# A change to a kernel

A Trainium2 kernel in Tile. Each change is traced through the code before it is run; then its result is given, and at the end why.

## The inputs

From the reference program:

~~~python
kernel_name = 'mk_xattn_ffn_d1_seqx_r2_9b4629'
~~~

The reference program's inputs, by name, type and shape:

~~~text
x: float32 [8, 1024, 512]
ctx_768: float32 [8, 64, 384]
L0_xattn_Wq: float32 [512, 512]
L0_xattn_Wk: float32 [384, 512]
L0_xattn_Wv: float32 [384, 512]
L0_xattn_Wo: float32 [512, 512]
L0_xattn_bo: float32 [512]
L0_ffn_w_gate: float32 [2048, 512]
L0_ffn_w_up: float32 [2048, 512]
L0_ffn_w_down: float32 [512, 2048]
~~~

## The kernel

This version passes the check below. Parts that the changes do not touch are left out, as marked.

~~~python
from contextlib import ExitStack
import concourse.bass as bass
import concourse.tile as tile
from concourse import mybir
from concourse.bass import ts
from concourse.masks import make_identity
from concourse._compat import with_exitstack
F32 = mybir.dt.float32
BF16 = mybir.dt.bfloat16
U16 = mybir.dt.uint16
FP8 = mybir.dt.float8e4
AF = mybir.ActivationFunctionType
ALU = mybir.AluOpType
AX = mybir.AxisListType
PSUM = bass.MemoryType.PSUM
ET = mybir.EngineType
ALL = {ET.PE, ET.Activation, ET.DVE, ET.Pool, ET.SP}
P = 128
HEADS = 8
EPS = 1e-5
CLIP = 1e-5
MAGIC = 12582912.0
# ... lines 23 to 37 left out
):
    nc = tc.nc
    B, S, D = x.shape
    L, C = context.shape[1:]
    FF = w_gate.shape[0]
    ND = D // P
    NC = C // P
    NF = FF // P
    NS = FF // 512
    BL = B * L
    NT = S // P
    NQ = NT // 2
    NU = B * NT
    LEAD = 6
    HALF = FF // 2
    assert D == 512 and L * 2 == P and D == HEADS * 64 and BL == 512
    const = ctx.enter_context(tc.tile_pool(name="const", bufs=1))
    apool = ctx.enter_context(tc.tile_pool(name="apool", bufs=1))
    small = ctx.enter_context(tc.tile_pool(name="small", bufs=4))
    fpool = ctx.enter_context(tc.tile_pool(name="fpool", bufs=2))
    psum = ctx.enter_context(tc.tile_pool(name="psum", bufs=1, space=PSUM))
    ctx.enter_context(tc.manual_schedule(engines=ALL))
    rounds = {"product": [6, 7], "bank": [0, 1, 2, 3, 4, 5], "x": [6], "z": [7], "y": [7]}
    def next_bank(kind, name):
        n = rounds[kind].pop(0)
        rounds[kind].append(n)
        return psum.tile([P, 512], F32, tag=f"bank_{n}", name=name)
    def product(name):
        return next_bank("product", name)
    def bank(name):
        return next_bank("bank", name)
    def transposed(name):
        return bank(name).rearrange("p (n m) -> p n m", n=ND)
    ident = const.tile([P, P], F32, name="ident")
    make_identity(nc, ident)
    six = const.tile([P, 2, P], F32, name="p_sum_6")
    magic = const.tile([P, 1], F32, name="magic")
    nc.vector.memset(magic, MAGIC)
    minus_magic = const.tile([P, 1], F32, name="minus_magic")
    nc.vector.memset(minus_magic, -MAGIC)
    neg_half = const.tile([P, 1], F32, name="neg_half")
    nc.gpsimd.memset(neg_half, -0.5)
    wq_t = const.tile([P, ND, D], F32, name="wq_t")
    wo_sb = const.tile([P, ND, D], F32, name="wo_sb")
    bo_sb = const.tile([P, D], F32, name="bo_sb")
    k_t = const.tile([P, ND, BL], F32, name="k_t")
    v_t = const.tile([P, ND, BL], F32, name="v_t")
    wg_t = const.tile([P, NF, ND // 2, P], U16, name="wg_t")
    arena = const.tile([P, 2 * ND * FF], BF16, name="arena")
    wu_t = arena[:, : ND * FF // 2].bitcast(U16).rearrange("p (n c f) -> p n c f", n=NF, c=ND // 2)
    wd_t = arena[:, ND * FF // 2 :][:, : ND * FF // 2].bitcast(U16)
    wd_t = wd_t.rearrange("p (f d) -> p f d", f=NF // 2)
    sums_room = arena[:, ND * FF :].bitcast(F32).rearrange("p (i n) -> p i n", n=2 * P)
    p_sums = [sums_room[:, i].rearrange("p (c t) -> p c t", c=2) for i in range(4)] + [six]
    value_sums = [
        [sums_room[:, ts(2 + 3 * i + j, 2)] for j in range(3)] for i in range(2)
    ]
    def every_other(pairs, e):
        return pairs.bitcast(FP8).rearrange("p (m e) -> p e m", e=2)[:, e]
    def in_chunks(whole):
        return whole.rearrange("q (c p e) -> q c e p", p=P, e=2)
    def as_chunks(row):
        return row.rearrange("q (c e p) -> q c e p", p=P, e=2)
    score_rooms = [const.tile([P, ND, 512], F32, name=f"score_w_{i}") for i in range(3)]
    value_rooms = [const.tile([P, ND, D], F32, name=f"value_w_{i}") for i in range(3)]
    x_room = const.tile([P, 12 * D], F32, name="x_room")
    ones = x_room[:, 10 * D :][:, :P]
    nc.vector.memset(ones, 1.0)
    ln_room = const.tile([P, 4 * D], F32, name="ln_room")
    room = const.tile([P, 6 * D * 2], F32, name="room")
# ... lines 108 to 113 left out
    LATE = NU - 10
# ... lines 115 to 117 left out
    w_step = const.tile([P, 3], F32, name="w_step")
    w_scale = const.tile([P, 3], F32, name="w_scale")
    x_in = x.rearrange("b (p q r) d -> b q p r d", p=P, q=NQ)
    x_out = out.rearrange("b (p q r) d -> b q p r d", p=P, q=NQ)
    x_tiles = {}
    def load_x(pair):
        t = x_room[:, ts(pair % 6, 2 * D)].rearrange("p (r d) -> p r d", r=2)
        nc.sync.dma_start(out=t, in_=x_in[pair // NQ, pair % NQ])
        x_tiles[pair] = t
    def x_tile(i):
        return x_tiles[i // 2][:, i % 2, :]
    at = 0
    def early(*shape):
        nonlocal at
        n = 2 * shape[0] * shape[1]
        t = arena[:, at : at + n].bitcast(F32).rearrange("p (n d) -> p n d", n=shape[0])
        at += n
        return t
# ... lines 136 to 140 left out
    def transpose_context(c):
        held["context", c] = pt = transposed(f"ctx_tp_{c}")
        for k in range(NC):
            n, d = (0, k) if c == NC else (1 + k, c)
            nc.tensor.transpose(pt[:, k, :], ctx_sb[:, n, ts(d, P)], ident)
    def copy_context(c, copy):
        frm = held["context", c][:, :NC, :]
        if c == NC:
            copy(ctx_t[:, :, : 2 * L], frm)
        else:
            copy(ctx_t[:, c, 2 * L :], frm.rearrange("p n m -> p (n m)"))
    early_cols, late_cols = slice(0, 2 * L), slice(2 * L, BL)
    def project_context(w_sb, j, cols, name):
        pm = bank(f"{name}_{j}")[:, : cols.stop - cols.start]
        for c in range(NC):
            nc.tensor.matmul(
                pm, lhsT=w_sb[:, c, ts(j, P)], rhs=ctx_t[:, c, cols],
                start=(c == 0), stop=(c == NC - 1),
            )
        held[name, j] = pm
    def copy_projected(to, j, cols, name, copy):
        copy(to[:, j, cols], held[name, j])
    def transpose_wq(j):
        held["wq", j] = pt = transposed(f"wq_tp_{j}")
        for n in range(ND):
            nc.tensor.transpose(pt[:, n, :], wq_sb[:, n, ts(j, P)], ident)
    def centre_wq(j):
        row = held["wq", j].rearrange("p n m -> p (n m)")
        st = small.tile([P, 6], F32, tag="st", name=f"st_wq_{j}")
        nc.vector.bn_stats(st, row)
        mv = small.tile([P, 2], F32, tag="mv", name=f"mv_wq_{j}", bufs=8)
        nc.vector.bn_aggr(mv, st)
        nc.vector.tensor_scalar(wq_t[:, j, :], row, mv[:, 0:1], None, ALU.subtract)
    score_w, value_w = {}, {}
    held = {}
    def score_products(two, c):
        for b in (2 * two, 2 * two + 1):
            score_w[b] = score_rooms[b % 3]
        pm = [bank(f"score_ps_{two}_{c}_{h}") for h in range(2)]
        for j in range(ND):
            for h in range(2):
                rows = slice(64 * h, 64 * h + 64)
                nc.tensor.matmul(
                    pm[h][:, ts(j, P)], lhsT=wq_t[rows, j, ts(c, P)],
                    rhs=k_t[rows, j, ts(two, 2 * L)], start=True, stop=True,
                )
        held["score", c] = pm
    def score_copies(two, c, h, copy):
        frm = held["score", c][h].rearrange("p (j b l) -> p b j l", j=ND, b=2)
        for b in range(2):
            to = score_w[2 * two + b][:, c, :].rearrange("p (j h l) -> p h j l", j=ND, h=2)
            copy(to[:, h], frm[:, b])
    def value_products(two, j):
        for b in (2 * two, 2 * two + 1):
            value_w[b] = value_rooms[b % 3]
        pm = [bank(f"value_ps_{two}_{j}_{h}") for h in range(2)]
        for h in range(2):
            rows = slice(64 * h, 64 * h + 64)
            nc.tensor.matmul(
                pm[h], lhsT=v_t[rows, j, ts(two, 2 * L)], rhs=wo_sb[rows, j, :],
                start=True, stop=True,
            )
        held["value", j] = pm
    def value_copies(two, j, h, copy):
        for b in range(2):
            to = value_w[2 * two + b][64 * h : 64 * h + 64, j, :]
            frm = held["value", j][h][64 * b : 64 * b + 64, :]
            if j == 0 and h == 0:
                nc.vector.tensor_tensor(to, frm, bo_sb[64 * b : 64 * b + 64, :], ALU.add)
            else:
                copy(to, frm)
    def norm_stats(src, name, gain):
        mv = mean_var(src, name)
        return mv, inverse_std(mv, name, gain)
    def mean_var(src, name):
        st = small.tile([P, 6], F32, tag="st", name=f"st_{name}")
        nc.vector.bn_stats(st, src)
        mv = small.tile([P, 2], F32, tag="mv", name=f"mv_{name}", bufs=8)
        nc.vector.bn_aggr(mv, st)
        return mv
    def inverse_std(mv, name, gain):
        ve = small.tile([P, 1], F32, tag="ve", name=f"ve_{name}")
        nc.gpsimd.tensor_scalar(ve, mv[:, 1:2], EPS, gain, ALU.add, ALU.mult)
        rs = small.tile([P, 1], F32, tag="rs", name=f"rs_{name}", bufs=8)
        nc.gpsimd.tensor_tensor(rs, ve, neg_half, ALU.pow)
        return rs
    def act_scale(am, steps, name, dq=None):
        step = small.tile([P, 1], F32, tag="step", name=f"step_{name}")
        nc.vector.tensor_scalar(step, am, CLIP, 1.0 / 127.0, ALU.max, ALU.mult)
        scale = small.tile([P, 1], F32, tag="scale", name=f"scale_{name}")
        nc.vector.reciprocal(scale, step)
        if dq is None:
            dq = small.tile([P, 2], F32, tag="dq", name=f"dq_{name}")
        n = steps.shape[1]
        nc.vector.tensor_scalar(dq[:, :n], steps, step, None, ALU.mult)
        return scale, dq
    def split(src, name):
        halves = apool.tile([P, 2, D], U16, tag=f"{name[0]}2", name=f"split_{name}")
        nc.gpsimd.tensor_copy(halves, src.bitcast(U16).rearrange("p (d h) -> p h d", h=2))
        halves_t = apool.tile([P, 2 * ND, P], U16, tag=f"{name[0]}2_t", name=f"split_t_{name}")
        nc.sync.dma_start_transpose(out=halves_t, in_=halves.rearrange("p h d -> p (h d)"))
        return halves_t
    def join(copy, halves_t, name):
        whole = apool.tile(
            [P, ND, P], F32, tag=f"{name[0]}_t", name=f"{name[0]}_t_{name}", bufs=1 + (name[0] == "p")
        )
        copy(
            whole.rearrange("p c t -> p (c t)").bitcast(U16).rearrange("p (m h) -> p h m", h=2),
            halves_t.rearrange("p (h c) t -> p h (c t)", h=2),
        )
        return whole
    class Attention:
        def __init__(self, i):
            self.i, self.b, self.name = i, i // NT, f"a{i}"
        def transpose_x(self):
            self.x = x_tile(self.i)
            self.pt = transposed(f"x_tp_{self.name}")
            for c in range(ND):
                nc.tensor.transpose(self.pt[:, c, :], self.x[:, ts(c, P)], ident)
        def copy_x(self):
            self.x_t = apool.tile([P, ND, P], F32, tag="x_t", name=f"x_t_{self.name}")
            nc.scalar.copy(self.x_t, self.pt)
        def split_x(self):
            self.x = x_tile(self.i)
            self.x2_t = split(self.x, f"x_{self.name}")
        def join_x(self):
            self.x_t = join(nc.scalar.copy, self.x2_t, f"x_{self.name}")
        def split_p(self):
            self.p2_t = split(self.p.rearrange("p h l -> p (h l)"), f"p_{self.name}")
        def join_p(self):
            self.p_t = join(nc.gpsimd.tensor_copy, self.p2_t, f"p_{self.name}")
        def stats(self):
            _, self.rs = norm_stats(x_tile(self.i), self.name, 64.0)
        def scores(self, chunks):
            if chunks[0] == 0:
                self.pm = product(f"scores_{self.name}")
            for c in chunks:
                nc.tensor.matmul(
                    self.pm, lhsT=self.x_t[:, c, :], rhs=score_w[self.b][:, c, :],
                    start=(c == 0), stop=(c == ND - 1),
                )
        def softmax(self, between):
            self.less_maximum()
            self.exponentials()
            between()
            self.sums()
            self.probabilities()
        def less_maximum(self):
            pm = self.pm.rearrange("p (h l) -> p h l", h=HEADS)
            mx = small.tile([P, HEADS], F32, tag="mx", name=f"mx_{self.name}")
            nc.vector.tensor_reduce(mx, pm, AX.X, ALU.max)
            self.p = apool.tile([P, HEADS, L], F32, tag="p", name=f"p_{self.name}", bufs=2)
            nc.vector.tensor_tensor(
                self.p, pm, mx.unsqueeze(2).to_broadcast([P, HEADS, L]), ALU.subtract
            )
        def exponentials(self):
            nc.scalar.activation(self.p, self.p, AF.Exp, scale=self.rs)
        def sums(self):
            sm = small.tile([P, HEADS], F32, tag="sm", name=f"sm_{self.name}")
            nc.vector.tensor_reduce(sm, self.p, AX.X, ALU.add)
            self.rc = small.tile([P, HEADS], F32, tag="rc", name=f"rc_{self.name}")
            nc.vector.reciprocal(self.rc, sm)
        def probabilities(self):
            rc = self.rc.unsqueeze(2).to_broadcast([P, HEADS, L])
            nc.gpsimd.tensor_tensor(self.p, self.p, rc, ALU.mult)
        def transpose_p(self):
            self.pt = transposed(f"p_tp_{self.name}")
            p = self.p.rearrange("p h l -> p (h l)")
            for j in range(ND):
                nc.tensor.transpose(self.pt[:, j, :], p[:, ts(j, P)], ident)
        def copy_p(self):
            self.p_t = apool.tile([P, ND, P], F32, tag="p_t", name=f"p_t_{self.name}", bufs=2)
            nc.scalar.copy(self.p_t, self.pt)
        def output(self, chunks):
            if chunks[0] == 0:
                self.pm = product(f"attn_{self.name}")
            for j in chunks:
                nc.tensor.matmul(
                    self.pm, lhsT=self.p_t[:, j, :], rhs=value_w[self.b][:, j, :],
                    start=(j == 0), stop=(j == ND - 1),
                )
        def residual(self):
            nc.vector.tensor_tensor(self.x, self.pm, self.x, ALU.add)
    def block(b, i, j):
        return value_w[b][:, ts(i, 2), ts(j, 2 * P)]
    def value_sum(b, i):
        s6, s1, s7 = value_sums[b % 2]
        if i == 0:
            nc.gpsimd.tensor_tensor(s6, block(b, 0, 0), block(b, 0, 1), ALU.add)
        elif i == 1:
            nc.gpsimd.tensor_tensor(block(b, 0, 1), block(b, 0, 1), block(b, 1, 1), ALU.subtract)
        elif i == 2:
            nc.gpsimd.tensor_tensor(s1, block(b, 1, 1), s6, ALU.subtract)
        else:
            nc.vector.scalar_tensor_tensor(s7, s1, -1.0, block(b, 1, 0), ALU.mult, ALU.subtract)
    class Pair:
        def __init__(self, i):
            self.tiles = att[2 * i], att[2 * i + 1]
            self.b, self.name, self.banks = self.tiles[0].b, f"pair{i}", {}
        def p(self, t, i):
            return self.tiles[t].p_t[:, ts(i, 2), :]
        def sum(self, i):
            p11, p12, p21, p22 = (self.p(t, i) for t in range(2) for i in range(2))
            a, b, op = (
                (p11, p21, ALU.subtract), (p11, p22, ALU.add), (p11, p12, ALU.add),
                (p22, p12, ALU.subtract), (p21, p22, ALU.add),
            )[i]
            nc.gpsimd.tensor_tensor(p_sums[i], a, b, op)
        def product(self, which):
            s6, s1, s7 = value_sums[self.b % 2]
            p, w, first = {
                "x1": (self.p(0, 0), block(self.b, 0, 1), True),
                "x2": (p_sums[1], s1, False),
                "x3": (self.p(1, 1), s7, False),
                "x4": (p_sums[3], block(self.b, 1, 0), False),
                "z1": (p_sums[0], block(self.b, 0, 0), True),
                "z2": (p_sums[4], s6, False),
                "y": (p_sums[2], block(self.b, 1, 1), True),
            }[which]
            if first:
                self.banks[which[0]] = next_bank(which[0], f"{which[0]}_{self.name}")
            pm = self.banks[which[0]][:, : 2 * P]
            for c in range(2):
                nc.tensor.matmul(
                    pm, lhsT=p[:, c, :], rhs=w[:, c, :], start=first and c == 0,
                    stop=c == 1, skip_group_check=not first,
                )
            t, n, op = {
                "x1": (0, 1, ALU.add), "x2": (1, 1, ALU.add), "x3": (1, 0, ALU.subtract),
                "x4": (0, 0, ALU.subtract), "z1": (1, 0, ALU.subtract), "z2": (1, 1, ALU.add),
                "y": (0, 1, ALU.add),
            }[which]
            to = self.tiles[t].x[:, ts(n, 2 * P)]
            return lambda: nc.vector.tensor_tensor(to, to, pm, op)
    class FeedForward:
        def __init__(self, i):
            self.i, self.name = i, f"f{i}"
            self.last = i == NU - 1
        def stats(self):
            self.x = x_tile(self.i)
            self.mv, self.rs = norm_stats(self.x, self.name, 1.0)
        def normalise(self):
            self.ln = ln_room[:, ts(self.i % 2, D)]
            nc.vector.tensor_scalar(
                self.ln, self.x, self.mv[:, 0:1], self.rs, ALU.subtract, ALU.mult
            )
        def scale_x(self):
            am = small.tile([P, 1], F32, tag="am", name=f"am_x_{self.name}")
            nc.vector.tensor_reduce(am, self.ln, AX.X, ALU.max, apply_absolute_value=True)
            late = late_dq[:, ts(self.i % 8, 2)] if self.i >= LATE else None
            self.scale, self.dq = act_scale(am, w_step[:, 0:2], f"x_{self.name}", late)
        def quantise_x(self):
            self.round_x()
            self.shrink_x()
            self.turn_x()
        def round_x(self):
            nc.scalar.activation(self.ln, self.ln, AF.Identity, bias=magic, scale=self.scale)
        def shrink_x(self):
            self.xq = fpool.tile([P, D], BF16, tag="xq", name=f"xq_{self.name}", bufs=1)
            nc.gpsimd.tensor_scalar(
                as_chunks(self.xq), in_chunks(self.ln), -MAGIC, 1.0, ALU.add, ALU.mult
            )
        def turn_x(self):
            if self.i >= LATE:
                self.xq_t = late_xq_t[:, ts(self.i % 8, ND), :]
            else:
                self.xq_t = fpool.tile([P, ND, P], BF16, tag="xq_t", name=f"xq_t_{self.name}")
            nc.sync.dma_start_transpose(out=self.xq_t, in_=self.xq)
        def gate_up(self, s):
            if s == 0:
                self.h, self.ps = [], {}
                n = 4 if self.last else 2
                self.am = small.tile([P, n], F32, tag="am_h", name=f"am_h_{self.name}")
            if s % 2 == 0:
                self.h.append(h_rooms[(2 * self.i + s // 2) % 3])
            pg = bank(f"g_{self.name}_{s}")
            pu = bank(f"u_{self.name}_{s}")
            for ps, w_t in ((pg, wg_t), (pu, wu_t)):
                for c in range(ND):
                    rhs = w_t[:, ts(s, 4), c // 2, :].bitcast(FP8)
                    nc.tensor.matmul(
                        ps, lhsT=self.xq_t[:, c, :],
                        rhs=rhs.rearrange("p n (f e) -> p n e f", e=2)[:, :, c % 2],
                        start=(c == 0), stop=(c == ND - 1),
                    )
            self.ps[s] = pg, pu
        def intermediate(self, s):
            self.gated(s)
            self.largest(s)
        def gated(self, s):
            pg, pu = self.ps[s]
            h = self.h[s // 2]
            sg = ln_room[:, 2 * D + s % 2 * D :][:, :D]
            nc.scalar.activation(sg, pg, AF.Silu, scale=self.dq[:, 0:1])
            nc.vector.scalar_tensor_tensor(
                h[:, ts(s % 2, 512)], pu, self.dq[:, 1:2], sg, ALU.mult, ALU.mult
            )
        def largest(self, s):
            h = self.h[s // 2]
            if self.last:
                part = h[:, ts(s % 2, 512)]
                nc.vector.tensor_reduce(
                    self.am[:, s : s + 1], part, AX.X, ALU.max, apply_absolute_value=True
                )
            elif s % 2 == 1:
                nc.vector.tensor_reduce(
                    self.am[:, s // 2 : s // 2 + 1], h, AX.X, ALU.max, apply_absolute_value=True
                )
        def scale_h(self):
            am = small.tile([P, 1], F32, tag="am", name=f"am_{self.name}")
            nc.vector.tensor_reduce(am, self.am, AX.X, ALU.max)
            self.scale, self.dq = act_scale(am, w_step[:, 2:3], f"h_{self.name}")
        def quantise_h(self):
            self.hq_t = hq_t_rooms[self.i % 2]
            for i in range(2):
                h = self.h[i]
                nc.scalar.activation(h, h, AF.Identity, bias=magic, scale=self.scale)
                hq = hq_rooms[i]
                nc.gpsimd.tensor_scalar(
                    as_chunks(hq), in_chunks(h), -MAGIC, 1.0, ALU.add, ALU.mult
                )
                nc.sync.dma_start_transpose(out=self.hq_t[:, ts(i, NF // 2), :], in_=hq)
        def output(self):
            pm = product(f"down_{self.name}")
            for f in range(NF):
                nc.tensor.matmul(
                    pm, lhsT=self.hq_t[:, f, :], rhs=every_other(wd_t[:, f // 2, :], f % 2),
                    start=(f == 0), stop=(f == NF - 1),
                )
            nc.vector.scalar_tensor_tensor(
                self.x, pm, self.dq[:, 0:1], self.x, ALU.mult, ALU.add
            )
            pair = self.i // 2
            if self.i == NU - 2:
                nc.sync.dma_start(out=x_out[pair // NQ, pair % NQ][:, 0, :], in_=self.x)
            elif self.i % 2 == 1:
                nc.sync.dma_start(out=x_out[pair // NQ, pair % NQ], in_=x_tiles[pair])
        def quantise_h_last(self):
            self.hq_t = last_hq_t
            h = self.h[0]
            for q in range(2):
                nc.scalar.activation(
                    h[:, ts(q, 512)], h[:, ts(q, 512)], AF.Identity, bias=magic, scale=self.scale
                )
            nc.vector.tensor_scalar(self.h[1], self.h[1], self.scale, MAGIC, ALU.mult, ALU.add)
            nc.vector.tensor_scalar(
                as_chunks(hq_rooms[1]), in_chunks(self.h[1]), -MAGIC, 1.0, ALU.add, ALU.mult
            )
            for q in range(2):
                nc.gpsimd.tensor_scalar(
                    as_chunks(hq_rooms[0][:, ts(q, 512)]), in_chunks(h[:, ts(q, 512)]),
                    -MAGIC, 1.0, ALU.add, ALU.mult,
                )
            for i in (1, 0):
                nc.sync.dma_start_transpose(
                    out=self.hq_t[:, ts(i, NF // 2), :], in_=hq_rooms[i]
                )
# ... lines 498 to 521 left out
    def load_chunk(n):
        i, c = divmod(n, 4)
        w = weights[i][0]
        t = spare[places[i][c]]
        if i < 2:
            nc.sync.dma_start(
                out=t.rearrange("p (n d) -> p n d", d=D),
                in_=w[ts(c, 4 * P), :].rearrange("(n p) d -> p n d", p=P),
            )
        else:
            nc.sync.dma_start(out=t, in_=w[ts(c, P), :])
        chunks[i, c] = t
    sums = [small.tile([P, 4], F32, tag=f"wsum_{i}", name=f"wsum_{i}", bufs=1) for i in range(3)]
    unused = arena[:, 6 * NC * D :][:, :2048]
    def chunk_sum(n, on_scalar):
        i, c = divmod(n, 4)
        t, to = chunks[i, c], sums[i][:, c : c + 1]
        if on_scalar:
            nc.scalar.activation(unused, t, AF.Abs, accum_out=to)
        else:
            nc.vector.tensor_reduce(to, t, AX.X, ALU.add, apply_absolute_value=True)
    def weight_total(i):
        held["total", i] = small.tile([P, 1], F32, tag="wtot", name=f"wtot_{i}")
        nc.vector.tensor_reduce(held["total", i], sums[i], AX.X, ALU.add)
    def spread_total(i):
        held["mean", i] = pm = product(f"wtot_ps_{i}")
        nc.tensor.matmul(pm[:, 0:1], lhsT=ones, rhs=held["total", i], start=True, stop=True)
    def weight_scale(i):
        nc.vector.tensor_scalar(
            w_step[:, i : i + 1], held["mean", i][:, 0:1], 1.0 / (FF * D), CLIP, ALU.mult, ALU.max
        )
        nc.vector.reciprocal(w_scale[:, i : i + 1], w_step[:, i : i + 1])
    rounded_by = {}
    def part(n):
        return chunks[n // 8, n % 8 // 2][:, ts(n % 2, 1024)]
    def round_half(n, where):
        scale = w_scale[:, n // 8 : n // 8 + 1]
        rounded_by[n] = where
        if where == "a":
            nc.scalar.activation(part(n), part(n), AF.Identity, bias=magic, scale=scale)
        else:
            engine = nc.vector if where == "v" else nc.gpsimd
            engine.tensor_scalar(part(n), part(n), scale, MAGIC, ALU.mult, ALU.add)
    def shrink_half(n):
        tag = ("x2", "p2", "x2_t", "p2_t")[n % 4]
        held["half", n] = wq = apool.tile([P, 2 * D], BF16, tag=tag, name=f"wq_{n}")
        if rounded_by[n] == "a":
            nc.gpsimd.tensor_scalar(wq, part(n), -MAGIC, 1.0, ALU.add, ALU.mult)
        else:
            held["half", n] = signs = wq[:, :D].bitcast(FP8)
            nc.scalar.activation(signs, part(n), AF.Sign, bias=minus_magic, saturate=False)
    def clip_half(n):
        wq = held["half", n]
        clipped = apool.tile([P, 2 * D], FP8, tag="clipped", name=f"clipped_{n}", bufs=2)
        held["half", n] = clipped
        nc.vector.tensor_scalar(clipped, wq, -1.0, 1.0, ALU.max, ALU.min, saturate=False)
    def turn_half(n):
        i, c, g = n // 8, n % 8 // 2, n % 2
        w_t = weights[i][1]
        if i < 2:
            to = w_t[:, 4 * c + 2 * g :][:, :2].rearrange("p n c f -> p (n c) f")
        else:
            to = w_t[:, ts(g, 4), ts(c, P)]
        nc.sync.dma_start_transpose(out=to, in_=held["half", n].bitcast(U16))
    att = [Attention(i) for i in range(NU)]
    ffn = [FeedForward(i) for i in range(NU)]
    both = list(range(ND // 2)), list(range(ND // 2, ND))
    every = list(range(ND))
# ... lines 590 to 599 left out
    copies = {"a": nc.scalar.copy, "v": nc.vector.tensor_copy}
    def ffn_stats(part):
        f = ffn[0]
        if part == "a":
            f.x = x_tile(0)
            f.mv = mean_var(f.x, f.name)
        elif part == "b":
            f.rs = inverse_std(f.mv, f.name, 1.0)
        elif part == "c":
            f.normalise()
            f.scale_x()
        else:
            {"d": f.round_x, "e": f.shrink_x, "f": f.turn_x}[part]()
    def keep(table, i, value):
        table[i] = value
# ... lines 615 to 658 left out
    order = """
        load.0 load.1 load.2 load.6 load_x.0 load.3 chunk.0 chunk.1 chunk.2 chunk.3 context.3
        load.4 load.5 copy_context.3.v load_x.1 chunk.4 k.2 k.0 copy_k.2.v k.1 copy_k.0.a k.3
        copy_k.1.v wq.1 copy_k.3.v wq.2 centre_wq.1 wq.3 context.1 context.2 copy_context.1.a
        context.0 centre_wq.2 copy_context.2.a transpose_x.0 copy_context.0.a copy_x.0
        centre_wq.3 wq.0 chunk.5 chunk.6 chunk.7 mean_var.0 load_x.2 v.1 centre_wq.0 v.0
        inverse_std.0 copy_v.1.a v.3 sum.0.a v_late.1 copy_v.3.v mean_var.1 copy_v.0.v
        inverse_std.1 score.3 sum.1.v score.1 score_copies.3.a k_late.0 score_copies.1.a
        score_copies.3.v sum.2.a score_copies.1.v copy_v_late.1.v copy_k_late.0.v score.0
        sum.3.a score.2 score_copies.0.v k_late.3 score_copies.2.v score_copies.2.a total.0
        score_copies.0.a spread.0 v_late.2 copy_k_late.3.a scale.0 round.0.v round.5.a
        round.6.g value.3 mean_var.3 round.4.g shrink.0 round.2.v v_late.3 inverse_std.3
        value_copies.3.a turn.0 value_copies.3.v round.3.a value.0 mean_var.2 sum.4.a scores.0
        value_copies.0.v inverse_std.2 copy_v_late.2.v sum.5.a round.1.v copy_v_late.3.v
        transpose_x.1 maximum.0 sum.6.a v.2 k_late.1 copy_v.2.a sum.7.v exp.0 v_late.0
        copy_x.1 value_copies.0.a scores.1 sums.0 shrink.1 total.1 copy_v_late.0.v
        probabilities.0 mean_var.5 shrink.2 turn.1 copy_k_late.1.v inverse_std.5 round.7.a
        mean_var.4 turn.2 transpose_p.0 transpose_x.2 shrink.3 maximum.1 value.2 copy_p.0
        chunk.8 copy_x.2 inverse_std.4 chunk.9 spread.1 value.1 clip.3 shrink.4 scale.1 turn.3
        scores.2 value_copies.2.a value_copies.1.v round.13.g turn.4 exp.1 shrink.5
        value_copies.2.v value_copies.1.a round.9.g clip.5 shrink.6 transpose_x.3 sums.1
        round.14.g turn.5 attend.0 copy_x.3 maximum.2 probabilities.1 round.12.a turn.6
        round.8.g sum.9.v exp.2 shrink.7 round.15.a scores.3 round.10.g shrink.8 clip.7
        chunk.10 sums.2 round.11.g turn.7 shrink.9 residual.0 probabilities.2 transpose_p.1
        ffn.a shrink.10 chunk.11 transpose_x.4 k_late.2 maximum.3 copy_p.1 copy_x.4 sum.10.v
        exp.3 attend.1 turn.9 shrink.11 turn.8 copy_k_late.2.a sums.3 turn.11 sum.8.v sum.11.a
        probabilities.3 transpose_p.2 turn.10 scores.4 shrink.12 copy_p.2 total.2 residual.1
        shrink.13 clip.12 turn.12 transpose_x.5 maximum.4 shrink.14 spread.2 turn.13 copy_x.5
        scale.2 shrink.15 attend.2 round.21.a round.17.v turn.14 round.16.g clip.15 exp.4
        load_x.3 round.20.g round.22.v turn.15 shrink.16 sums.4 round.18.g transpose_p.3
        turn.16 shrink.17 residual.2 scores.5 ffn.b copy_p.3 round.19.g turn.17 mean_var.6
        shrink.18 probabilities.4 ffn.c turn.18 shrink.19 attend.3 inverse_std.6 round.23.g
        shrink.20 turn.19 maximum.5 ffn.d turn.20 shrink.21 exp.5 transpose_p.4 residual.3
        ffn.e transpose_x.6 copy_p.4 clip.21 ffn.f copy_x.6 sums.5 attend.4 shrink.22 turn.21
        probabilities.5 shrink.23 turn.22 turn.23 residual.4
    """
    for entry in order.split():
        kind, n, *on = entry.split(".")
        kinds[kind](int(n) if n.isdigit() else n, *on)
    loaded = LEAD // 2 + 1
    def quantised(k):
        if k < NU - 11:
            return [k + 1]
        late = {NU - 11: 10, NU - 10: 8, NU - 8: 6, NU - 6: 4}
        if k in late:
            return [NU - late[k], NU - late[k] + 1]
        return [NU - 2] if k == NU - 4 else []
    def downs(k):
        late = NU - 7
        if k < late:
            return [k - 1] if k > 0 else []
        return {late: [], NU - 1: [NU - 3, NU - 2], NU: [NU - 1]}.get(k, [k - 2])
    pairs = [Pair(i) for i in range(NU // 2)]
    rounds["product"] = rounds["bank"]
    for k in range(NU + 1):
        f = ffn[k] if k < NU else None
        a = att[k + LEAD] if k + LEAD < NU else None
        prev = att[k + LEAD - 1] if k == 0 else None
        after = att[k + LEAD + 1] if k + LEAD + 1 < NU else None
        quant, extra = ([ffn[i] for i in quantised(k)] + [None, None])[:2]
        pair = pairs[(k + LEAD - 2) // 2] if 2 <= k <= NU - LEAD + 1 else None
        parts = [("y", "x1", "z1", "x2"), ("x3", "z2", "x4")][k % 2] if pair else ()
        if k % 2 == 0 and loaded < NU // 2:
            load_x(loaded)
            loaded += 1
        if quant:
            quant.stats()
        if k > 0 and a:
            ffn[k - 1].quantise_h()
        if a:
            nc.scalar.preload_act_table(AF.Exp)
        if after:
            if k > 0:
                after.split_x()
            after.stats()
        if a:
            a.scores(every)
        def part(i):
            return pair.product(parts[i]) if i < len(parts) else lambda: None
        def between():
            if k == 0:
                after.copy_x()
            nc.scalar.preload_act_table(AF.Silu)
            read()
            if quant:
                quant.normalise()
        if k == 0:
            prev.transpose_p()
            prev.copy_p()
            after.transpose_x()
        if a:
            read = part(0)
            a.softmax(between)
            a.split_p()
        elif quant:
            quant.normalise()
        if pair and k % 2 == 0:
            pair.sum(3)
            pair.sum(4)
        if prev:
            prev.output(both[0])
        if f:
            f.gate_up(0)
            if not a:
                part(0)()
            f.intermediate(0)
        if prev:
            prev.output(both[1])
            prev.residual()
        part(1)()
        if extra:
            extra.stats()
        if f:
            f.gate_up(1)
        read = part(2)
        if f:
            f.gated(1)
        read()
        if f:
            f.largest(1)
            if not a:
                ffn[k - 1].quantise_h()
        if quant:
            quant.scale_x()
        if extra:
            extra.normalise()
        if k == NU - 3:
            ffn[NU - 1].normalise()
        if f:
            f.gate_up(2)
            f.intermediate(2)
        part(3)()
        if after and k > 0:
            after.join_x()
        if extra:
            extra.scale_x()
        if k == NU - 3:
            ffn[NU - 1].scale_x()
        if f:
            f.gate_up(3)
            f.intermediate(3)
        if a:
            a.join_p()
        for q in (quant, extra, ffn[NU - 1] if k == NU - 3 else None):
            if q:
                q.quantise_x()
        if k == NU - 4:
            ffn[NU - 1].stats()
        if a and k % 2 == 1:
            for i in (2, 0, 1):
                pairs[(k + LEAD) // 2].sum(i)
        for b, step in ((0, k), ((k + LEAD) // NT, (k + LEAD) % NT)):
            if step < 3 and b < B and (b > 0 or step == k):
                for i in ((0, 1), (2,), (3,))[step]:
                    value_sum(b, i)
        if f:
            f.scale_h()
            if f.last:
                f.quantise_h_last()
        if a:
            two, at = divmod(a.i, 2 * NT)
            if two + 1 < B // 2:
                if 8 <= at < 12:
                    score_products(two + 1, at - 8)
                    for h in range(2):
                        score_copies(two + 1, at - 8, h, nc.scalar.copy)
                elif 12 <= at:
                    value_products(two + 1, at - 12)
                    for h in range(2):
                        value_copies(two + 1, at - 12, h, nc.scalar.copy)
        for i in downs(k):
            if i == NU - 1:
                ffn[i].output_last()
            else:
                ffn[i].output()
_INS = [
    "x", "ctx_768", "L0_xattn_Wq", "L0_xattn_Wk", "L0_xattn_Wv", "L0_xattn_Wo", "L0_xattn_bo",
    "L0_ffn_w_gate", "L0_ffn_w_up", "L0_ffn_w_down",
]
_OUTS = [((8, 1024, 512), "float32")]
def kernel(**inputs):
# ... lines 840 to 843 left out
    from concourse.bass_utils import run_bass_kernel_spmd as _run
    nc = _bacc.Bacc("TRN2", target_bir_lowering=False, num_devices=1)
    arrays, args = {}, []
    for name in _INS:
        a = _np.ascontiguousarray(inputs[name])
        arrays[f"in_{name}_dram"] = a
        args.append(nc.dram_tensor(f"in_{name}_dram", a.shape, _mybir.dt.from_np(a.dtype), kind="ExternalInput").ap())
    for i, (shape, dtype) in enumerate(_OUTS):
        dt = _mybir.dt.from_np(_np.dtype(dtype))
        args.append(nc.dram_tensor(f"out_{i}_dram", shape, dt, kind="ExternalOutput").ap())
    with _tile.TileContext(nc) as tc:
        xattn_ffn_kernel(tc, *args)
    r = _run(nc, [arrays], core_ids=[0])
    got = tuple(r.results[0][f"out_{i}_dram"] for i in range(len(_OUTS)))
    return got[0]
~~~

## The check

Each version is built for the chip and then run in the instruction-level simulator with its race detector on. The run must end, and the outputs must be finite and agree with the reference within bounds. A version can fail by a data race, a semaphore race, a deadlock, NaN or inf, wrong values, a read of memory that it has not written, or a refusal by the build. The simulator fills memory that was never written with NaN and refuses most reads of bytes that still belong to an earlier tile. Tile gives a tile its slot at its first write; tiles of one tag take their slots in the order in which the code first writes them, while other ready work may be reordered; a deadlock over slots is found when the kernel is built.

## Change 1, to the kernel above

~~~diff
--- before.py
+++ after.py
@@ -70,7 +70,7 @@
         return bank(name).rearrange("p (n m) -> p n m", n=ND)
     ident = const.tile([P, P], F32, name="ident")
     make_identity(nc, ident)
-    six = const.tile([P, 2, P], F32, name="p_sum_6")
+    six = const.tile([P, 2, P], F32, name="block_sum")
     magic = const.tile([P, 1], F32, name="magic")
     nc.vector.memset(magic, MAGIC)
     minus_magic = const.tile([P, 1], F32, name="minus_magic")
@@ -88,10 +88,10 @@
     wd_t = arena[:, ND * FF // 2 :][:, : ND * FF // 2].bitcast(U16)
     wd_t = wd_t.rearrange("p (f d) -> p f d", f=NF // 2)
     sums_room = arena[:, ND * FF :].bitcast(F32).rearrange("p (i n) -> p i n", n=2 * P)
-    p_sums = [sums_room[:, i].rearrange("p (c t) -> p c t", c=2) for i in range(4)] + [six]
-    value_sums = [
+    block_sums = [sums_room[:, i].rearrange("p (c t) -> p c t", c=2) for i in range(4)] + [six]
+    score_sums, value_sums = (
         [sums_room[:, ts(2 + 3 * i + j, 2)] for j in range(3)] for i in range(2)
-    ]
+    )
     def every_other(pairs, e):
         return pairs.bitcast(FP8).rearrange("p (m e) -> p e m", e=2)[:, e]
     def in_chunks(whole):
@@ -221,7 +221,7 @@
     def inverse_std(mv, name, gain):
         ve = small.tile([P, 1], F32, tag="ve", name=f"ve_{name}")
         nc.gpsimd.tensor_scalar(ve, mv[:, 1:2], EPS, gain, ALU.add, ALU.mult)
-        rs = small.tile([P, 1], F32, tag="rs", name=f"rs_{name}", bufs=8)
+        rs = small.tile([P, 1], F32, tag="rs", name=f"rs_{name}", bufs=12)
         nc.gpsimd.tensor_tensor(rs, ve, neg_half, ALU.pow)
         return rs
     def act_scale(am, steps, name, dq=None):
@@ -242,7 +242,7 @@
         return halves_t
     def join(copy, halves_t, name):
         whole = apool.tile(
-            [P, ND, P], F32, tag=f"{name[0]}_t", name=f"{name[0]}_t_{name}", bufs=1 + (name[0] == "p")
+            [P, ND, P], F32, tag=f"{name[0]}_t", name=f"{name[0]}_t_{name}", bufs=2
         )
         copy(
             whole.rearrange("p c t -> p (c t)").bitcast(U16).rearrange("p (m h) -> p h m", h=2),
@@ -258,7 +258,7 @@
             for c in range(ND):
                 nc.tensor.transpose(self.pt[:, c, :], self.x[:, ts(c, P)], ident)
         def copy_x(self):
-            self.x_t = apool.tile([P, ND, P], F32, tag="x_t", name=f"x_t_{self.name}")
+            self.x_t = apool.tile([P, ND, P], F32, tag="x_t", name=f"x_t_{self.name}", bufs=2)
             nc.scalar.copy(self.x_t, self.pt)
         def split_x(self):
             self.x = x_tile(self.i)
@@ -285,11 +285,15 @@
             between()
             self.sums()
             self.probabilities()
-        def less_maximum(self):
-            pm = self.pm.rearrange("p (h l) -> p h l", h=HEADS)
+        def new_p(self):
+            self.p = apool.tile([P, HEADS, L], F32, tag="p", name=f"p_{self.name}", bufs=2)
+        def less_maximum(self, scores=None):
+            if scores is None:
+                scores = self.pm.rearrange("p (h l) -> p h l", h=HEADS)
+                self.new_p()
+            pm = scores
             mx = small.tile([P, HEADS], F32, tag="mx", name=f"mx_{self.name}")
             nc.vector.tensor_reduce(mx, pm, AX.X, ALU.max)
-            self.p = apool.tile([P, HEADS, L], F32, tag="p", name=f"p_{self.name}", bufs=2)
             nc.vector.tensor_tensor(
                 self.p, pm, mx.unsqueeze(2).to_broadcast([P, HEADS, L]), ALU.subtract
             )
@@ -321,41 +325,36 @@
                 )
         def residual(self):
             nc.vector.tensor_tensor(self.x, self.pm, self.x, ALU.add)
-    def block(b, i, j):
-        return value_w[b][:, ts(i, 2), ts(j, 2 * P)]
-    def value_sum(b, i):
-        s6, s1, s7 = value_sums[b % 2]
-        if i == 0:
-            nc.gpsimd.tensor_tensor(s6, block(b, 0, 0), block(b, 0, 1), ALU.add)
-        elif i == 1:
-            nc.gpsimd.tensor_tensor(block(b, 0, 1), block(b, 0, 1), block(b, 1, 1), ALU.subtract)
-        elif i == 2:
-            nc.gpsimd.tensor_tensor(s1, block(b, 1, 1), s6, ALU.subtract)
-        else:
-            nc.vector.scalar_tensor_tensor(s7, s1, -1.0, block(b, 1, 0), ALU.mult, ALU.subtract)
-    class Pair:
-        def __init__(self, i):
-            self.tiles = att[2 * i], att[2 * i + 1]
-            self.b, self.name, self.banks = self.tiles[0].b, f"pair{i}", {}
-        def p(self, t, i):
-            return self.tiles[t].p_t[:, ts(i, 2), :]
-        def sum(self, i):
-            p11, p12, p21, p22 = (self.p(t, i) for t in range(2) for i in range(2))
-            a, b, op = (
-                (p11, p21, ALU.subtract), (p11, p22, ALU.add), (p11, p12, ALU.add),
-                (p22, p12, ALU.subtract), (p21, p22, ALU.add),
-            )[i]
-            nc.gpsimd.tensor_tensor(p_sums[i], a, b, op)
+    def block(w, i, j):
+        return w[:, ts(i, 2), ts(j, 2 * P)]
+    def weight_sums(w, sums):
+        w11, w12, w21, w22 = (block(w, i, j) for i in range(2) for j in range(2))
+        nc.gpsimd.tensor_tensor(sums[0], w11, w12, ALU.add)
+        nc.gpsimd.tensor_tensor(w12, w22, w12, ALU.subtract)
+        nc.gpsimd.tensor_tensor(sums[1], sums[0], w22, ALU.subtract)
+        nc.gpsimd.tensor_tensor(sums[2], w21, sums[1], ALU.subtract)
+    class Seven:
+        def __init__(self, name, lefts, w, sums):
+            self.name, self.lefts, self.w, self.sums, self.banks = name, lefts, w, sums, {}
+        def left(self, t, i):
+            return self.lefts[t][:, ts(i, 2), :]
+        def add(self, order):
+            p11, p12, p21, p22 = (self.left(t, i) for t in range(2) for i in range(2))
+            for i in order:
+                a, b, op = (
+                    (p11, p21, ALU.subtract), (p11, p22, ALU.add), (p11, p12, ALU.add),
+                    (p12, p22, ALU.subtract), (p21, p22, ALU.add),
+                )[i]
+                nc.gpsimd.tensor_tensor(block_sums[i], a, b, op)
         def product(self, which):
-            s6, s1, s7 = value_sums[self.b % 2]
             p, w, first = {
-                "x1": (self.p(0, 0), block(self.b, 0, 1), True),
-                "x2": (p_sums[1], s1, False),
-                "x3": (self.p(1, 1), s7, False),
-                "x4": (p_sums[3], block(self.b, 1, 0), False),
-                "z1": (p_sums[0], block(self.b, 0, 0), True),
-                "z2": (p_sums[4], s6, False),
-                "y": (p_sums[2], block(self.b, 1, 1), True),
+                "x1": (self.left(0, 0), block(self.w, 0, 1), True),
+                "x2": (block_sums[1], self.sums[1], False),
+                "x3": (self.left(1, 1), self.sums[2], False),
+                "x4": (block_sums[3], block(self.w, 1, 0), False),
+                "z1": (block_sums[0], block(self.w, 0, 0), True),
+                "z2": (block_sums[4], self.sums[0], False),
+                "y": (block_sums[2], block(self.w, 1, 1), True),
             }[which]
             if first:
                 self.banks[which[0]] = next_bank(which[0], f"{which[0]}_{self.name}")
@@ -365,9 +364,36 @@
                     pm, lhsT=p[:, c, :], rhs=w[:, c, :], start=first and c == 0,
                     stop=c == 1, skip_group_check=not first,
                 )
+            return pm
+    class Pair:
+        def __init__(self, i):
+            self.tiles = att[2 * i], att[2 * i + 1]
+            self.b, self.name = self.tiles[0].b, f"pair{i}"
+        def start_scores(self):
+            lefts = [t.x_t for t in self.tiles]
+            self.seven = Seven(f"s_{self.name}", lefts, score_w[self.b], score_sums)
+        def start_output(self):
+            lefts = [t.p_t for t in self.tiles]
+            self.seven = Seven(f"o_{self.name}", lefts, value_w[self.b], value_sums)
+        def scores(self, which):
+            pm = self.seven.product(which)
+            if which == "y":
+                for t in self.tiles:
+                    t.new_p()
+            t, n = {"y": (0, 1), "x1": (0, 1), "z1": (1, 0), "x2": (1, 1)}.get(
+                which, {"x3": (1, 0), "z2": (1, 1), "x4": (0, 0)}.get(which)
+            )
+            to = self.tiles[t].p.rearrange("p h l -> p (h l)")[:, ts(n, 2 * P)]
+            if which in ("y", "z1", "x2", "x4"):
+                return lambda: nc.scalar.copy(to, pm)
+            if which == "x1":
+                return lambda: nc.vector.tensor_tensor(to, to, pm, ALU.subtract)
+            return lambda: nc.vector.tensor_tensor(to, pm, to, ALU.subtract)
+        def output(self, which):
+            pm = self.seven.product(which)
             t, n, op = {
-                "x1": (0, 1, ALU.add), "x2": (1, 1, ALU.add), "x3": (1, 0, ALU.subtract),
-                "x4": (0, 0, ALU.subtract), "z1": (1, 0, ALU.subtract), "z2": (1, 1, ALU.add),
+                "x1": (0, 1, ALU.subtract), "x2": (1, 1, ALU.subtract), "x3": (1, 0, ALU.add),
+                "x4": (0, 0, ALU.add), "z1": (1, 0, ALU.subtract), "z2": (1, 1, ALU.add),
                 "y": (0, 1, ALU.add),
             }[which]
             to = self.tiles[t].x[:, ts(n, 2 * P)]
@@ -695,14 +721,14 @@
     for entry in order.split():
         kind, n, *on = entry.split(".")
         kinds[kind](int(n) if n.isdigit() else n, *on)
-    loaded = LEAD // 2 + 1
+    load_x(4)
     def quantised(k):
         if k < NU - 11:
             return [k + 1]
         late = {NU - 11: 10, NU - 10: 8, NU - 8: 6, NU - 6: 4}
         if k in late:
             return [NU - late[k], NU - late[k] + 1]
-        return [NU - 2] if k == NU - 4 else []
+        return {NU - 5: [NU - 2], NU - 4: [NU - 1]}.get(k, [])
     def downs(k):
         late = NU - 7
         if k < late:
@@ -710,113 +736,142 @@
         return {late: [], NU - 1: [NU - 3, NU - 2], NU: [NU - 1]}.get(k, [k - 2])
     pairs = [Pair(i) for i in range(NU // 2)]
     rounds["product"] = rounds["bank"]
+    FIRST = NT // 2
     for k in range(NU + 1):
         f = ffn[k] if k < NU else None
-        a = att[k + LEAD] if k + LEAD < NU else None
-        prev = att[k + LEAD - 1] if k == 0 else None
-        after = att[k + LEAD + 1] if k + LEAD + 1 < NU else None
         quant, extra = ([ffn[i] for i in quantised(k)] + [None, None])[:2]
-        pair = pairs[(k + LEAD - 2) // 2] if 2 <= k <= NU - LEAD + 1 else None
-        parts = [("y", "x1", "z1", "x2"), ("x3", "z2", "x4")][k % 2] if pair else ()
-        if k % 2 == 0 and loaded < NU // 2:
-            load_x(loaded)
-            loaded += 1
+        alone = att[k + LEAD] if k < 2 else None
+        after = att[k + LEAD + 2] if k + LEAD + 2 < NU else None
+        even = k % 2 == 0
+        scored = pairs[(k + LEAD) // 2] if even and FIRST <= (k + LEAD) // 2 < NU // 2 else None
+        soft = pairs[(k + LEAD - 1) // 2] if not even and FIRST <= (k + LEAD - 1) // 2 < NU // 2 else None
+        joined = pairs[(k + LEAD - 2) // 2] if even and FIRST <= (k + LEAD - 2) // 2 < NU // 2 else None
+        done = pairs[(k + 3) // 2] if not even and 3 <= k < NU - 6 else None
+        if k == NU - 6:
+            done = pairs[-1]
+        if k == 0:
+            prev = att[LEAD - 1]
+            prev.transpose_p()
+            prev.copy_p()
+            att[LEAD + 1].transpose_x()
+            att[LEAD + 1].stats()
         if quant:
             quant.stats()
-        if k > 0 and a:
+        if soft:
+            for t in (1, 0):
+                soft.tiles[t].sums()
+            soft.tiles[1].probabilities()
+        if k > 0 and f:
             ffn[k - 1].quantise_h()
-        if a:
+        if soft:
+            soft.tiles[1].split_p()
+            soft.tiles[0].probabilities()
+        if joined and k < NU - 6:
+            joined.tiles[0].join_p()
+        if after:
+            after.split_x()
+            after.stats()
+        def part(which):
+            if scored:
+                return scored.scores(which)
+            return done.output(which) if done else lambda: None
+        if alone:
             nc.scalar.preload_act_table(AF.Exp)
-        if after:
-            if k > 0:
-                after.split_x()
-            after.stats()
-        if a:
-            a.scores(every)
-        def part(i):
-            return pair.product(parts[i]) if i < len(parts) else lambda: None
-        def between():
-            if k == 0:
-                after.copy_x()
-            nc.scalar.preload_act_table(AF.Silu)
-            read()
-            if quant:
+            alone.scores(every)
+            def between():
+                if k == 0:
+                    att[LEAD + 1].copy_x()
+                nc.scalar.preload_act_table(AF.Silu)
                 quant.normalise()
+            alone.softmax(between)
+            alone.split_p()
         if k == 0:
-            prev.transpose_p()
-            prev.copy_p()
-            after.transpose_x()
-        if a:
-            read = part(0)
-            a.softmax(between)
-            a.split_p()
-        elif quant:
+            prev.output(both[0])
+        if k == NU - 6:
+            f.gate_up(0)
+        read = part("y")
+        read()
+        part("x1")()
+        if quant and not alone:
             quant.normalise()
-        if pair and k % 2 == 0:
-            pair.sum(3)
-            pair.sum(4)
-        if prev:
-            prev.output(both[0])
+        if soft:
+            soft.tiles[0].split_p()
         if f:
-            f.gate_up(0)
-            if not a:
-                part(0)()
+            if k != NU - 6:
+                f.gate_up(0)
             f.intermediate(0)
-        if prev:
+        if k == 0:
             prev.output(both[1])
             prev.residual()
-        part(1)()
+        part("z1")()
+        part("x2")()
         if extra:
             extra.stats()
         if f:
             f.gate_up(1)
-        read = part(2)
-        if f:
             f.gated(1)
-        read()
+        part("x3")()
+        part("z2")()
         if f:
             f.largest(1)
-            if not a:
-                ffn[k - 1].quantise_h()
         if quant:
             quant.scale_x()
+        if scored:
+            t = scored.tiles[1]
+            t.less_maximum(t.p)
         if extra:
             extra.normalise()
-        if k == NU - 3:
-            ffn[NU - 1].normalise()
+        if not even and 5 + k // 2 < NU // 2:
+            load_x(5 + k // 2)
         if f:
             f.gate_up(2)
             f.intermediate(2)
-        part(3)()
-        if after and k > 0:
+        part("x4")()
+        if after:
             after.join_x()
+        if scored:
+            t = scored.tiles[0]
+            t.less_maximum(t.p)
         if extra:
             extra.scale_x()
-        if k == NU - 3:
-            ffn[NU - 1].scale_x()
         if f:
             f.gate_up(3)
-            f.intermediate(3)
-        if a:
-            a.join_p()
-        for q in (quant, extra, ffn[NU - 1] if k == NU - 3 else None):
+            f.gated(3)
+        if soft:
+            soft.tiles[1].join_p()
+            if k == NU - 7:
+                soft.tiles[0].join_p()
+        for q in (quant, extra):
             if q:
                 q.quantise_x()
-        if k == NU - 4:
-            ffn[NU - 1].stats()
-        if a and k % 2 == 1:
-            for i in (2, 0, 1):
-                pairs[(k + LEAD) // 2].sum(i)
-        for b, step in ((0, k), ((k + LEAD) // NT, (k + LEAD) % NT)):
-            if step < 3 and b < B and (b > 0 or step == k):
-                for i in ((0, 1), (2,), (3,))[step]:
-                    value_sum(b, i)
+        if scored:
+            nc.scalar.preload_act_table(AF.Exp)
+            for t in (1, 0):
+                scored.tiles[t].exponentials()
+            nc.scalar.preload_act_table(AF.Silu)
+        if f:
+            f.largest(3)
+        if alone:
+            alone.join_p()
+        if even and 2 <= k < NU - 6 or k == NU - 7:
+            following = pairs[(k + 5) // 2]
+            following.start_output()
+            following.seven.add((2, 0, 1, 3, 4))
+        elif not even and k < NU - 8:
+            following = pairs[(k + LEAD + 1) // 2]
+            following.start_scores()
+            following.seven.add((2, 0, 1, 3, 4))
+        b, at = divmod(k + LEAD + 2, NT)
+        if at == 0 and b < B:
+            weight_sums(score_w[b], score_sums)
+        if k == 2 or at == 4 and b < B:
+            weight_sums(value_w[0 if k == 2 else b], value_sums)
         if f:
             f.scale_h()
             if f.last:
                 f.quantise_h_last()
-        if a:
-            two, at = divmod(a.i, 2 * NT)
+        if k + LEAD < NU:
+            two, at = divmod(k + LEAD, 2 * NT)
             if two + 1 < B // 2:
                 if 8 <= at < 12:
                     score_products(two + 1, at - 8)
~~~

### Trace

1. The hunks in order.
 - `six` is renamed, which changes a label only.
 - `p_sums` becomes `block_sums`. The two old `value_sums` triples become `score_sums` (indices 4..9) and `value_sums` (10..15) of `sums_room`.
 - `rs` goes from 8 to 12 buffers, and `x_t` from 1 to 2 in `join` and `copy_x`.
 - `less_maximum` can take SBUF scores, and `new_p` allocates `p`.
 - `weight_sums`, `Seven` and the new `Pair` use the seven-product scheme for scores too, on banks 6 and 7.
 - `load_x(4)` runs before the loop. `quantised` moves tiles 62 and 63.
 - The loop is rewritten around `alone`, `scored`, `soft`, `joined` and `done`.

2. Space, since buffers grow.
 - Printed const tiles: ident 512, six 1024, wq_t, wo, k_t, v_t and wg_t 8192 each, bo 2048, arena 32768, score and value rooms 24576 each, x_room 24576, ln_room 8192, room 24576. That is 183808, plus about 160 of small ones.
 - apool: x2, p2, x2_t, p2_t and clipped 2048 each, x_t, p_t and p 4096 each, so 22528. fpool 3072. small about 2050 at 32 bytes a slot.
 - Total is about 211600 against about 208 KiB. Lines 108 to 113 and 115 to 117 are left out. `room` is exactly 3 h rooms (12288), 2 hq (4096) and 2 hq_t (8192), so those can be views. The printed sum fits, with a little over 1 KiB to spare.

3. Does the algebra hold with flipped signs? Let u=w22-w12, s0=w11+w12, s1=s0-w22, s2=w21-s1.
 - X1=a11·u. X2=X1+(a11+a22)s1=a11w11+a22s1. X3=X2+a22s2=a11w11+a22w21. X4=X3+(a12-a22)w21=a11w11+a12w21=C11.
 - Y-X1=a11w12+a12w22=C12. X3-Z1=a21w11+a22w21=C21. Z2-X2=a21w12+a22w22=C22.
 - In `scores`, x1 does `to, to, pm`, giving Y-X1; x3 and z2 do `to, pm, to`, giving X3-Z1 and Z2-X2; x4 copies to (0,0). In `output` the signs are x1 -, x2 -, x3 +, z1 -, z2 +, x4 +, y +. Every quadrant comes out right.
 - `weight_sums` overwrites w12 only after `sums[0]` has read it, and nothing later needs the old w12.

4. Which weights are altered, and when? B=8, NT=8, NU=64, FIRST=4.
 - Plain scores at k=0 and 1 (tiles 6, 7) use `score_w[0]`, which is never altered. `weight_sums(score_w[1])` is at the end of k=0; its first use is pair 4 at k=2.
 - Batch 1 scores run at k=2,4,6,8; `score_w[2]` is summed at the end of k=8 and first used at k=10. It was filled at k=2..5, in room 2.
 - `value_w[0]` is summed at k=2, after the plain `prev.output` at k=0; pair 3 uses it at k=3. Batch 1 is summed at k=4 and used at k=5..11; batch 2 at k=12, used from k=13. The last, b=7, is summed at k=52 and first used by pair 28 at k=53.
 - Room reuse: value b=5 goes to room 2 at k=22..25, and b=2 ends at k=19. Score b=5 goes to room 2 at k=18..21, and b=2 ends at k=16. No live weights are overwritten.

5. `block_sums` has one set for two uses. An odd k ends with adds for the scores of k+1; an even k ends with adds for the output of k+1. The products of the current iteration precede those adds in code, and the overlap is a tracked WAR. k=57 adds for pair 31, and `done = pairs[-1]` reads them at k=58. `start_scores` at k=1 gives pair 4, at k=55 pair 31. The indices meet.

6. Slots of `x_t`. At k=0 tile 6 and the copy for tile 7 hold two; joining tile 8 needs tile 6's slot, freed by `alone.scores` earlier. k=1 joins 9 after tile 7's scores. k=2 joins 10 on tile 8's slot, whose last read is x1 or the adds; k=3 joins 11 on tile 9's, last read by x3 at k=2. All releases precede.

7. Slots of `p` and `p_t`. At k=2 `new_p` twice needs tiles 6 and 7 split, done at k=0 and 1. At k=4 it needs both splits of k=3. For `p_t`, tiles 6 and 7 are read until x3 of k=3; tile 9 joins late in k=3 and tile 8 at k=4. At k=57 tiles 63 and 62 both join after pair 30's products.

8. Can `p2_t` (one buffer) deadlock? At odd k `tiles[0].split_p()` queues a transpose on SP that needs `tiles[1].join_p()`, which stands later in code on GpSimd.
 - GpSimd before that join has the split copy for tile 0 (needs p2, freed by tile 1's transpose) and `inverse_std`. Neither waits on SP work behind the blocked transpose.
 - Behind it on SP are only `load_x` and `turn_x`, needed by later iterations. `after.split_x` and the `quantise_h` transposes were queued earlier, so the scalar-engine join and the down products proceed. GpSimd reaches the join and SP is released. The wait is long but not circular.

9. PSUM. y and z1 both take bank_7: y is read at once by `read()`, before z1's first write. x2 adds onto bank 6 after x1's read. The Trainium skill's PSUM page says a matmul without `first_mm` adds where the bit is set; x1 and z1 start their groups with `start`, and x and z sit in different banks. Evacuation is by ScalarE and VectorE, never GpSimd.

10. Data before read. `load_x` at odd k loads pair 5+k//2: k=3 puts pair 6 in slot 0, after ffn 1's store at the end of k=2. `split_x` of tile 12 at k=4 follows. The `p` halves: tile 1 has z1, x2, x3 and z2 before its `less_maximum`; tile 0 has y, x1 and x4. `rs` of tile 8 is made at k=0 and used at the end of k=2; about two or three allocations per iteration stay below 12.

11. The tail. Tiles 62 and 63 are quantised at k=59 and 60, after pair 31 at k=58. Their `late_xq_t` slots 6 and 7 belonged to 54 and 55, used by k=55. `quantise_h(k-1)` for k=58..63 moves earlier: room 0 at k=59 follows ffn 56's output at k=58. `output_last` is partly left out and unchanged. Exp is preloaded after `gated(3)`, and Silu again after the exponentials.

12. Weighing: no fault was followed to the end. The riskiest new access is the second `p2_t` transpose, closed by `soft.tiles[1].join_p()`, which depends on nothing behind it. The remaining doubt is the thin space margin with lines left out. The forecast is that the check is met.

Verdict before the run: it passes the check (chance of passing: 82 in 100).

### Result

The version passed the check.

## Why change 1 passed

A near version deadlocked:

~~~text
DeadlockException: Deadlock detected!
Tile split_t_p_a58_9908 (needed by I-9909, InstDmaTransposeAnt from kernel.py::241) is waiting for a slot of tag 'p2_t' of pool 'apool' (bufs=1); all of that tag's slots are held by split_t_p_a59_9882.
Tile xq_f55_10007 (needed by I-10008, InstTensorScalarPtr from kernel.py::426) is waiting for a slot of tag 'xq' of pool 'fpool' (bufs=1); all of that tag's slots are held by xq_f54_10003.
If the tiles on a line above must be live at the same time, raise bufs= for their tag or give some of them another tag.
  line 907, in kernel: with _tile.TileContext(nc) as tc:
~~~

From that version to this one:

~~~diff
--- before.py
+++ after.py
@@ -767,5 +767,5 @@
             soft.tiles[1].split_p()
             soft.tiles[0].probabilities()
-        if joined:
+        if joined and k < NU - 6:
             joined.tiles[0].join_p()
         if after:
@@ -838,4 +838,8 @@
             f.gate_up(3)
             f.gated(3)
+        if soft:
+            soft.tiles[1].join_p()
+            if k == NU - 7:
+                soft.tiles[0].join_p()
         for q in (quant, extra):
             if q:
@@ -848,10 +852,8 @@
         if f:
             f.largest(3)
-        if soft:
-            soft.tiles[1].join_p()
         if alone:
             alone.join_p()
         if even and 2 <= k < NU - 6 or k == NU - 7:
-            following = pairs[(k + 4) // 2]
+            following = pairs[(k + 5) // 2]
             following.start_output()
             following.seven.add((2, 0, 1, 3, 4))
~~~

The easiest place to break was GpSimd's order around the single-buffer tags `p2_t` and `xq`. At odd k, `soft.tiles[0].split_p()` queues a transpose on SP whose `p2_t` slot is freed only by `soft.tiles[1].join_p()` on GpSimd. SP and GpSimd each take their work in code order under `manual_schedule`.

In the near version that join stood after the `for q in (quant, extra)` loop. At k=53, `quantised` returns 54 and 55, and `soft` is pair 29 (tiles 58, 59). GpSimd reaches `shrink_x` of f55, which needs the `xq` slot of f54. That is freed by f54's `turn_x`, queued on SP behind a58's transpose, which waits for a59's join, later on GpSimd. The message prints both waits: `split_t_p_a58` against `split_t_p_a59`, and `xq_f55` against `xq_f54`; the queue links come from the code. Odd iterations before 53 quantise one tile, so they lack this edge.

Here the join stands before that loop, so the slot is released first. The rule fits the message and the code: a bufs=1 slot frees only when its holder's last access, read or write, has finished.

The near version's `(k + 4) // 2` would also give pair 30 at k=57, where `(k + 5) // 2` gives 31; not run. The build stopped, so nothing reached a chip.

The trace in hindsight. The forecast was right. Step 8 decided it: it found the `p2_t` wait and the join that ends it, without naming the `xq` edge that the join's place also avoids.

Step 8 is false in "`turn_x`, needed by later iterations": at k=53 f54's `turn_x` is needed in the same iteration, by f55's `shrink_x`. It is harmless here because the join comes first.

Step 2 is false in "about 2050": the printed `small` tags take 67 slots, 2144 bytes, so the printed total is about 211712 and the margin about 1,100 bytes.

Step 2's view of `room` rested on left-out lines; step 11 is false in "partly left out": none of the body of `output_last` is printed. The pass settles the space doubt and the build's slot check.

To carry over. When a join that frees a one-buffer tile moves among other work on its engine, check each instruction ahead of it for a slot freed only by a DMA queued behind the transpose awaiting that join, above all in iterations that handle two tiles.
